# A change to a kernel

A Trainium2 kernel in raw Bass. Each change is traced through the code before it is run; then its result is given, and at the end why.

## The inputs

From the reference program:

~~~python
kernel_name = 'mk_vit_tower_cls_d1_tok_img768_r4_64a31e'
~~~

The reference program's inputs, by name, type and shape:

~~~text
x: float32 [4, 3, 512, 192]
cls_tok: float32 [1, 1, 192]
L0_tok_freq_bands: float32 [6]
L0_tok_W: float32 [192, 6912]
L0_attn_Wq: float32 [192, 64]
L0_attn_Wk: float32 [192, 64]
L0_attn_Wv: float32 [192, 192]
L0_attn_Wf: float32 [192, 64]
L0_attn_bf: float32 [64]
L0_attn_Wo: float32 [192, 192]
L0_attn_gamma: float32 [192]
L0_attn_beta: float32 [192]
L0_ffn_router_w: float32 [192, 8]
L0_ffn_w_gate: float32 [8, 192, 192]
L0_ffn_w_up: float32 [8, 192, 192]
L0_ffn_w_down: float32 [8, 192, 192]
L0_ffn_ws_gate: float32 [192, 768]
L0_ffn_ws_up: float32 [192, 768]
L0_ffn_ws_down: float32 [768, 192]
L0_ffn_sg_w: float32 [192, 1]
L0_ffn_sg_b: float32 [1]
~~~

## The kernel

This version passes the check below. Parts that the changes do not touch are left out, as marked.

~~~python
from contextlib import ExitStack
import numpy as np
import concourse.bass as bass
from concourse import mybir
F32 = mybir.dt.float32
F32R = mybir.dt.float32r
BF16 = mybir.dt.bfloat16
I32 = mybir.dt.int32
ALU = mybir.AluOpType
ACT = mybir.ActivationFunctionType
AX_X = mybir.AxisListType.X
P = 128
# ... lines 13 to 16 left out
DB = D - P
NF = 6
M = 64
NE = 8
HS = 768
NCS = HS // P
NT = T // P
J = C3 * D
JC = J // P
NG = 2 * JC + 1
SLOTS = 3
CLS = 2
NR = NE + 2
NTOK = B * T + CLS
NBLK = B * NT + 1
NQ = B * NCS
NQB = 19
NTILE = (2 * NTOK - NE) // P + NE
XD = D + DB
ROW = XD + 2
C_DEST, C_GATE = XD, XD + 1
GROUPS = (1, 2, 4, 5, 5, 5, 7, 5, 5)
NXS = 22
NYR = 4
EL = 4
EP = 8
SP_ = 2
LNS = 14
TOPS = 12
GSTEPS = 3
FX = 16
PSTEPS = 20
RSQRT_SEED = float(0x5F3759DF)
TWO_PI = float(np.float32(2.0 * np.pi))
HALF_PI = float(np.float32(0.5 * np.pi))
LN_EPS = 1e-5
DEN_EPS = 1e-6
MAX_ODDS = float(np.float32(1e6) - np.float32(1.0))
CLIP = 20.0
FAR = 1e30
TOK = ((0, 1), (2, 3))
DN0, RT, A0, A1, A2 = 3, 4, 5, 6, 7
XT, GU, HT, YB = (5, 6), (0, 2), 7, 1
CLS_UP = (5, 6, 7)
# ... lines 61 to 68 stand in the diff
                     ("rank", NE), ("o_a", D), ("o_b", D), ("dest", 2 * NBLK), ("iota", NTILE)):
    PACK[name_] = (sum(n for _, n in PACK.values()), cols_)
PACKED = sum(n for _, n in PACK.values())
def build(nc, xT, wT, lead, cls_tok, packed, wsa, wsb, wds, wea, web, wdea, wdeb, blank, slots, ydram, out):
    with ExitStack() as ctx:
        def sb(name, shape, dt=F32):
            return ctx.enter_context(nc.sbuf_tensor(name, shape, dt))
        def sem(name):
            return ctx.enter_context(nc.semaphore(name))
        with ExitStack() as first:
            w_tok = first.enter_context(nc.sbuf_tensor("w_tok", [P, NG, 2 * 3, D], F32))
            feat = first.enter_context(nc.sbuf_tensor("feat", [P, SLOTS, 6, T], F32))
            fx = first.enter_context(nc.sbuf_tensor("fx", [P, FX + (JC + 1) * T], F32))
        f_col = fx[:, 0:NF + 3]
        x = fx[:, FX:FX + (JC + 1) * T].rearrange("p (k t) -> p k t", t=T)
        e_hi, e_lo, e_b = (sb(n, [P, NE, 2 * D], F32R) for n in ("e_hi", "e_lo", "e_b"))
        sr = sb("sr", [P, 2, D])
        yr = sb("yr", [P, NYR, D])
        with ExitStack() as second:
            raw_a = second.enter_context(nc.sbuf_tensor("raw_a", [P, NE, 2 * D], F32))
            raw_b = second.enter_context(nc.sbuf_tensor("raw_b", [P, NE, 2 * D], F32))
        with ExitStack() as third:
            xs = third.enter_context(nc.sbuf_tensor("xs", [P, NXS, ROW], F32))
            wd_ea = third.enter_context(nc.sbuf_tensor("wd_ea", [P, NE, D], F32))
            wd_eb = third.enter_context(nc.sbuf_tensor("wd_eb", [P, NE, D], F32))
        yin = sb("yin", [P, 2, B, NT, D])
        pad = sb("pad", [P, SLOTS * 6 * T - 2 * B * NT * D + FX])
        s_ring = sb("s_ring", [P, 2, T])
        hid_ring = sb("hid_ring", [P, 3, T])
        pack = sb("pack", [P, PACKED])
        def part(name, lo=0, hi=P):
            c0, n = PACK[name]
            return pack[lo:hi, c0:c0 + n]
        wqk_a, wff_a, wv_a, wo_a, gb_a = (part(n) for n in ("qk_a", "ff_a", "v_a", "o_a", "gb_a"))
        wqk_b, wff_b, wv_b, wo_b = (part(n) for n in ("qk_b", "ff_b", "v_b", "o_b"))
        gb_b, neg_bf, sgb = part("gb_b", 0, DB), part("neg_bf"), part("sgb")
        ident, causal = part("ident"), part("causal")
        rank = part("rank")
        iota = part("iota", 0, 1)
        dest = part("dest").bitcast(I32).rearrange("p (c n) -> p c n", c=2)
        wr_raw = part("wr").rearrange("p (h n) -> p h n", h=2)
        wra_hi, wra_lo, wrb = (sb(n, [P, NR], F32R) for n in ("wra_hi", "wra_lo", "wrb"))
        qk_scale, p_sign = sb("qk_scale", [P, 1]), sb("p_sign", [P, 1])
        half_pi, warm = sb("half_pi", [P, 1]), sb("warm", [P, 1])
        one = sb("one", [P, 1])
# ... lines 114 to 124 left out
        with nc.sbuf_tensor("r", [P, 7, T], F32) as r:
# ... lines 126 to 136 left out
        with ExitStack() as fifth:
            fifth.enter_context(nc.sbuf_tensor("pad_x", [P, 4 * T], F32))
# ... lines 139 to 141 left out
        xn_c = sb("xn_c", [P, 1, D])
        xc = sb("xc", [P, 4, CLS], F32R)
        ht_cls = sb("ht_cls", [P, NCS * CLS])
        state = sb("state", [P, D + 1])
        s_c = sb("s_c", [P, 1])
        st, mv = sb("st", [P, NT, 6]), sb("mv", [P, NT, 2])
        ve, y, ya = sb("ve", [P, NT]), sb("y", [P, NT]), sb("ya", [P, NT])
        den, rden = sb("den", [P, NT]), sb("rden", [P, NT])
        lg, lg2 = sb("lg", [P, NT, NE + 1]), sb("lg2", [P, NT, NE])
        top = sb("top", [P, 4, NT])
        key = sb("key", [P, NT, NE])
        oh1, oh2 = sb("oh1", [P, NT + 1, NE]), sb("oh2", [P, NT + 1, NE])
        oh12 = sb("oh12", [P, NT + 1, NE], BF16)
        dz, ez, iz = sb("dz", [P, NT, 2]), sb("ez", [P, NT, 2]), sb("iz", [P, NT, 2])
        om, p2 = sb("om", [P, NT]), sb("p2", [P, NT])
        alpha = sb("alpha", [P, NBLK])
        rks = sb("rks", [P, NT + 2, NE])
        cnt, nbk, dold, nxt = sb("cnt", [P, NE]), sb("nbk", [P, NE]), sb("dold", [P, NE]), sb("nxt", [P, 1])
        aft, nba, new = sb("aft", [P, NE]), sb("nba", [P, NE]), sb("new", [P, NE])
        nbi = sb("nbi", [P, NE], I32)
        incl, excl, gap, dd = sb("incl", [P, NE]), sb("excl", [P, NE]), sb("gap", [P, NE]), sb("dd", [P, NE])
        th, base, grow = sb("th", [P, NE]), sb("base", [P, NE]), sb("grow", [P, NE])
        slot, past = sb("slot", [P, NT + 1, NE]), sb("past", [P, NT + 1, NE])
        sl1, sl2 = sb("sl1", [P, NT + 1, NE]), sb("sl2", [P, NT + 1, NE])
        posf = sb("posf", [P, NT + 1, 2])
        posi = sb("posi", [P, 2, NT + 1, 2], I32)
        em_z, em_r, em_w = sb("em_z", [1, NTILE, NE - 1]), sb("em_r", [1, NTILE]), sb("em_w", [1, NTILE])
        emap, emapi = sb("emap", [1, NTILE]), sb("emapi", [1, NTILE], I32)
        ps = ctx.enter_context(nc.psum_tensor("ps", [P, 8, 512], F32))
        R_E, R_PHI, R_S, R_P, R_C, R_QK, R_K = range(7)
        k_rows = r[:, 0, P:NT * P].rearrange("p (j m) -> p j m", m=P)
        states = spare[:, 2:4, :].rearrange("p i t -> p (i t)")[:, 0:(NT - 1) * (D + 1)].rearrange(
            "p (j d) -> p j d", d=D + 1)
        def at_of(a):
            return r[:, R_E:R_E + 1, 2 * P:3 * P] if a == 0 else r[:, 0:4, 0:P]
        def xt_b(a):
            return r[:, R_P, :] if a == 0 else spare[:, 0, :]
        names = """w_small ws_in wds_in wde_in cls_in blank_in split_hi split_done router_split consts_ok zeroed
            n_first r_first sin_first cos_first wt_first n_ready r_raw r_ready sin_ready tok_group
            h_ready ln_step xn_ready xpose1 xta_ready xtb_ready qk_psum f_psum v01_psum v23_psum v_ready
            e_ready ee_ready odds_ready oddsc_ready s_ready scan_ready c_ready p_ready phi_ready
            qk_ready k_in at_psum at_diag kt_psum kt_ready state_psum state_step state_ready av_psum den_ready rden_ready hh_ready hn_ready
            xpose2 nta_ready ntb_ready wo_psum h2_ready xn2_ready xpose3 xh_ready xl_ready
            lg_psum top_step dz_ready ez_ready gt_step oh_ready gates_ready rank_psum rk_ready pos_step slots_ready emap_ready
            payb_ready scat
            g_psum u_psum silu_ready hid_ready down_ready down_half out_ready
            eraw_in esplit_hi esplit_done rxt_psum rxh_ready rxl_ready rgu_psum rsilu_ready rhid_ready
            rht_psum rhtr_ready rdn_psum ry_ready hidt_zero
            gc_psum siluc_ready hidc_ready htc_psum htc_ready downc_ready sharedc_ready
            yc_in done_step last_half final_ready finalc_ready out_dma clsout_dma"""
        S = {n: sem(n) for n in names.split()}
        (w_small, ws_in, wds_in, wde_in, cls_in, blank_in, split_hi, split_done, router_split, consts_ok, zeroed,
         n_first, r_first, sin_first, cos_first, wt_first, n_ready, r_raw, r_ready, sin_ready, tok_group,
         h_ready, ln_step, xn_ready, xpose1, xta_ready, xtb_ready, qk_psum, f_psum, v01_psum, v23_psum, v_ready,
         e_ready, ee_ready, odds_ready, oddsc_ready, s_ready, scan_ready, c_ready, p_ready, phi_ready,
         qk_ready, k_in, at_psum, at_diag, kt_psum, kt_ready, state_psum, state_step, state_ready, av_psum, den_ready, rden_ready, hh_ready, hn_ready,
         xpose2, nta_ready, ntb_ready, wo_psum, h2_ready, xn2_ready, xpose3, xh_ready, xl_ready,
         lg_psum, top_step, dz_ready, ez_ready, gt_step, oh_ready, gates_ready, rank_psum, rk_ready, pos_step, slots_ready, emap_ready,
         payb_ready, scat,
         g_psum, u_psum, silu_ready, hid_ready, down_ready, down_half, out_ready,
         eraw_in, esplit_hi, esplit_done, rxt_psum, rxh_ready, rxl_ready, rgu_psum, rsilu_ready, rhid_ready,
         rht_psum, rhtr_ready, rdn_psum, ry_ready, hidt_zero,
         gc_psum, siluc_ready, hidc_ready, htc_psum, htc_ready, downc_ready, sharedc_ready,
         yc_in, done_step, last_half, final_ready, finalc_ready, out_dma, clsout_dma) = (S[n] for n in names.split())
        wt_in = [sem(f"wt_in{k}") for k in range(NG)]
        xc_in = [sem(f"xc_in{k}") for k in range(JC + 1)]
        xs_in = [sem(f"xs_in{g}") for g in range(len(GROUPS))]
        yscat = [sem(f"yscat{i}") for i in range(NYR)]
        y_in = [sem(f"y_in{b}") for b in range(B)]
        def width(a):
            cls = a == 0
            return (CLS, CLS, 1) if cls else (T, P, NT)
        def residual(a):
            return h_c[:, :, :] if a == 0 else H[:, a - 1, :, :]
        def normed(a):
            return xn_c if a == 0 else xn
        def payload(a, copy=0):
            t = pay_b if copy else pay_a[1 if a == 0 else a % 2]
            return t[0:CLS, NT:NT + 1, :] if a == 0 else t[:, 0:NT, :]
        def operands(a):
            if a == 0:
                return [xc[:, i, :] for i in range(4)]
            return [(X01, X23)[(a - 1) // 2][:, (a - 1) % 2, i, :] for i in range(4)]
        def choice(a):
            TP = width(a)[1]
            lo, hi = (NT, NT + 1) if a == 0 else (0, NT)
            return oh1[0:TP, lo:hi, :], oh2[0:TP, lo:hi, :]
        def alphas(a):
            TP = width(a)[1]
            return alpha[0:TP, NBLK - 1:NBLK] if a == 0 else alpha[0:TP, (a - 1) * NT:a * NT]
        def ranked(a):
            return NT + 1 if a == 1 else NT
        def scattered(a):
            return 16 * 2 * (a * NT + 1)
        def rank_place(a):
            return (RT, P) if a <= 2 else (A2, 0)
        def logit_bank(a):
            return A0 if a == B else RT
        def score_place(j):
            return ps[:, A2, j * P:(j + 1) * P]
        def gain_place(j):
            return ps[:, (A1, A1, A0)[j], (j % 2) * (D + 1):(j % 2 + 1) * (D + 1)]
        def state_at(i):
            return state[:, :] if i == 0 else states[:, i - 1, :]
        def x_block(k):
            return k // 2 if k < 2 * JC else JC
# ... lines 248 to 260 left out
        def _(sp):
            def load_x(b, k):
                sem_ = xc_in[k]
                if k < JC:
                    sp.dma_start(x[:, k, :], xT[b, k * P:(k + 1) * P, :]).then_inc(sem_, 16)
                else:
                    for half in range(2):
                        sp.dma_start(x[half * DB:(half + 1) * DB, k, :], xT[b, JC * P:J, :]).then_inc(sem_, 16)
            def load_wt(k):
                if k < 2 * JC:
                    j0 = (k // 2) * P
                    src = wT[j0:j0 + P, :, :].rearrange("j (c q i) o -> j c q (i o)", c=2, q=2)[:, :, k % 2, :]
                    sp.dma_start(w_tok[:, k, :, :].rearrange("p (c i) o -> p c (i o)", c=2), src).then_inc(wt_in[k], 16)
                else:
                    for half in range(2):
                        src = wT[JC * P:J, :, :].rearrange("j (c f) o -> j c f o", f=2)[:, :, half, :]
                        sp.dma_start(w_tok[half * DB:(half + 1) * DB, k, :, :], src).then_inc(wt_in[k], 16)
            sp.dma_start(fx[:, 0:FX + T], lead).then_inc(xc_in[0], 16)
            for c in range(2):
                src = wT[0:P, :, :].rearrange("j (c q i) o -> j c q (i o)", c=2, q=2)[:, c, 0, :]
                sp.dma_start(w_tok[:, 0, 3 * c:3 * c + 3, :].rearrange("p i o -> p (i o)"), src).then_inc(
                    (wt_first, wt_in[0])[c], 16)
            load_wt(1)
            sp.dma_start(pack[:, :], packed).then_inc(w_small, 16)
            for k in range(2, NG):
                if k % 2 == 0:
                    load_x(0, x_block(k))
                load_wt(k)
            sp.dma_start(raw_sa[:, :], wsa).then_inc(ws_in, 16)
            sp.dma_start(raw_sb[:, :], wsb).then_inc(ws_in, 16)
            def next_x(a):
                for k in range(JC + 1):
                    sp.wait_ge(r_ready, NG * a + min(2 * k + 2, NG))
                    load_x(a + 1, k)
            next_x(0)
            sp.dma_start(slots, blank).then_inc(blank_in, 16)
            sp.dma_start(w_down[:, :, :].rearrange("p c d -> p (c d)"), wds).then_inc(wds_in, 16)
            next_x(1)
            next_x(2)
            sp.wait_ge(tok_group, NG * B)
            for p in range(EL):
                cut = slice(p * NE // EL, (p + 1) * NE // EL)
                cols = slice(cut.start * 2 * D, cut.stop * 2 * D)
                sp.dma_start(raw_a[:, cut, :].rearrange("p e n -> p (e n)"), wea[:, cols]).then_inc(eraw_in, 16)
                sp.dma_start(raw_b[:, cut, :].rearrange("p e n -> p (e n)"), web[:, cols]).then_inc(eraw_in, 16)
            sp.wait_ge(esplit_done, EP)
            sp.dma_start(wd_ea[:, :, :].rearrange("p e d -> p (e d)"), wdea).then_inc(wde_in, 16)
            sp.dma_start(wd_eb[:, :, :].rearrange("p e d -> p (e d)"), wdeb).then_inc(wde_in, 16)
            sp.wait_ge(scat, scattered(B))
            s = 0
            for g, n in enumerate(GROUPS):
                if s >= NXS:
                    last = s + n - 1 - NXS
                    for i in range(NYR):
                        sp.wait_ge(yscat[i], 16 * (last // NYR + 1))
                sp.dma_start(xs[:, s % NXS:s % NXS + n, :],
                             slots[s * P:(s + n) * P, :].rearrange("(s p) c -> p s c", p=P)).then_inc(xs_in[g], 16)
                s += n
            for i in range(NYR):
                sp.wait_ge(yscat[i], 16 * len(range(i, NTILE, NYR)))
            for b in range(B):
                for c in range(2):
                    lo = c * NTOK + b * T
                    sp.dma_start(yin[:, c, b, :, :],
                                 ydram[lo:lo + T, :].rearrange("(i p) d -> p i d", p=P)).then_inc(y_in[b], 16)
            for c in range(2):
                lo = c * NTOK + B * T
                sp.dma_start(y_cls[:, c, :], ydram[lo:lo + CLS, :]).then_inc(yc_in, 16)
            def store(b):
                sp.wait_ge(final_ready, b + 1)
                sp.dma_start(out[b, 1:T + 1, :].rearrange("(i p) d -> p i d", p=P), H[:, b, :, :]).then_inc(out_dma, 16)
            for b in range(B - 1):
                store(b)
            for half, ready in enumerate((last_half, final_ready)):
                sp.wait_ge(ready, (1, B)[half])
                t0 = half * NT // 2
                sp.dma_start(out[B - 1, 1 + t0 * P:1 + (t0 + NT // 2) * P, :].rearrange("(i p) d -> p i d", p=P),
                             H[:, B - 1, t0:t0 + NT // 2, :]).then_inc(out_dma, 16)
            sp.wait_ge(out_dma, 16 * (B + 1))
            sp.wait_ge(clsout_dma, 16 * B)
        @block.gpsimd
        def _(pool):
            def rounds(a, k):
                q = NG * a + k
                if not (q < SLOTS):
                    pool.wait_ge(tok_group, q - SLOTS + 1)
                pool.wait_ge(xc_in[x_block(k)], x_parts(k) * (a + 1))
                for i in range(3):
                    fi = f_index(k, i)
                    ins = pool.tensor_scalar(feat[:, k % SLOTS, i, :].bitcast(I32), x[:, x_block(k), :],
                                             f_col[:, fi:fi + 1], 1.0, ALU.mult, ALU.mult)
                    if q == 0 and i < 2:
                        ins.then_inc(n_first, 1)
                ins.then_inc(n_ready, 1)
            def second_payload(a):
                pool.wait_ge(xn2_ready, a + 1)
                if a >= 2:
                    pool.wait_ge(scat, scattered(a - 1))
                for a_ in ((0, 1) if a == 1 else (a,)):
                    TP, nt = width(a_)[1:]
                    b0 = NBLK - 1 if a_ == 0 else (a_ - 1) * NT
                    one_, two_ = payload(a_), payload(a_, 1)
                    pool.tensor_copy(two_[:, :, 0:XD], one_[:, :, 0:XD])
                    for c, p_ in enumerate((one_, two_)):
                        ins = pool.tensor_copy(p_[:, :, C_DEST].bitcast(I32), dest[0:TP, c, b0:b0 + nt])
                ins.then_inc(payb_ready, 1)
            def scatter(a, t):
                if t == 0:
                    pool.wait_ge(blank_in, 16)
                    pool.wait_ge(payb_ready, a)
                    pool.wait_ge(gates_ready, a + 1)
                    pool.wait_ge(slots_ready, a)
                TP = CLS if t == NT else P
                for c in range(2):
                    idx = posi[0:TP, a % 2, t, c:c + 1]
                    pool.indirect_dma_start(slots, bass.IndirectOffsetOnAxis(ap=idx, axis=0),
                                            (pay_a[a % 2], pay_b)[c][0:TP, t, :], None).then_inc(scat, 16)
            def y_scatter(s):
                pool.wait_ge(ry_ready, s + 1)
                idx = xs[:, s % NXS, C_DEST:C_DEST + 1].bitcast(I32)
                pool.indirect_dma_start(ydram, bass.IndirectOffsetOnAxis(ap=idx, axis=0),
                                        yr[:, s % NYR, :], None).then_inc(yscat[s % NYR], 16)
            for b in range(B):
                for k in range(NG):
                    rounds(b, k)
                    if b >= 2:
                        if k == 1:
                            second_payload(b - 1)
# ... lines 389 to 397 stand in the diff
            for s in range(NTILE):
                y_scatter(s)
        @block.scalar
        def _(act):
            def sines(a, k, halves=(0, 1)):
                q = NG * a + k
                if q == 0:
                    for i in range(3):
                        act.wait_ge(r_raw, i + 1)
                        ins = act.activation(feat[:, 0, i, :], feat[:, 0, 3 + i, :], ACT.Sin, scale=TWO_PI)
                        ins.then_inc((sin_first, sin_ready)[i // 2], 1)
                    for lo, hi, folded, done in ((3, 4, r_first, cos_first), (4, 6, r_ready, sin_ready)):
                        act.wait_ge(folded, 1)
                        act.activation(feat[:, 0, lo:hi, :], feat[:, 0, lo:hi, :], ACT.Sin, bias=half_pi[:, :],
                                       scale=-TWO_PI).then_inc(done, 1)
                    halves = ()
                if 0 in halves:
                    act.wait_ge(r_ready, q + 1)
                    act.activation(feat[:, k % SLOTS, 0:3, :], feat[:, k % SLOTS, 0:3, :], ACT.Sin,
                                   scale=TWO_PI).then_inc(sin_ready, 1)
                if 1 in halves:
                    act.activation(feat[:, k % SLOTS, 3:6, :], feat[:, k % SLOTS, 3:6, :], ACT.Sin,
                                   bias=half_pi[:, :], scale=-TWO_PI).then_inc(sin_ready, 1)
            def take_h(b):
                act.wait_ge(tok_group, NG * (b + 1))
                if b == 0:
                    act.wait_ge(split_done, SP_)
                for i in range(2):
                    ins = act.activation(H[:, b, 2 * i:2 * i + 2, :].rearrange("p a b -> p (a b)"),
                                         ps[:, TOK[b % 2][i], 0:2 * D], ACT.Copy)
                ins.then_inc(h_ready, 1)
            def attn1(a):
                W, TP, nt = width(a)
                act.wait_ge(xpose1, a + 1)
                act.activation(xt_a[:, 0:W], ps[:, A0, 0:W], ACT.Copy).then_inc(xta_ready, 1)
            def take_v(a, i):
                W, TP, nt = width(a)
                if i == 0:
                    act.wait_ge(v01_psum, a + 1)
                else:
                    act.wait_ge(v23_psum, a)
                n = min(2, nt)
                ins = act.activation(v[0:TP, 2 * i:2 * i + n, 0:D],
# ... lines 441 to 502 left out
            def split_hi_piece(p):
                act.wait_ge(ws_in, 32)
                n = NCS * 2 * P // SP_
                cut, cols = slice(p * NCS // SP_, (p + 1) * NCS // SP_), slice(p * n, (p + 1) * n)
                act.activation(wa_hi[:, cut, :, :].rearrange("p c t n -> p (c t n)"), raw_sa[:, cols], ACT.Copy)
                act.activation(wb[:, cut, :, :].rearrange("p c t n -> p (c t n)"), raw_sb[:, cols],
                               ACT.Copy).then_inc(split_hi, 1)
            def expert_hi(p):
                act.wait_ge(eraw_in, 32 * EL)
                cut = slice(p * NE // EP, (p + 1) * NE // EP)
                act.activation(e_hi[:, cut, :].rearrange("p e n -> p (e n)"),
                               raw_a[:, cut, :].rearrange("p e n -> p (e n)"), ACT.Copy)
                act.activation(e_b[:, cut, :].rearrange("p e n -> p (e n)"),
                               raw_b[:, cut, :].rearrange("p e n -> p (e n)"), ACT.Copy).then_inc(esplit_hi, 1)
            def tile_high(s):
                act.wait_ge(rxt_psum, s + 1)
                if s >= 2:
                    act.wait_ge(rgu_psum, s - 1)
                act.activation(xhr[:, s % 2, :], ps[:, XT[s % 2], 0:2 * P], ACT.Copy).then_inc(rxh_ready, 1)
            def tile_silu(s):
                act.wait_ge(rgu_psum, s + 1)
                if s >= 2:
                    act.wait_ge(rhid_ready, s - 1)
                act.activation(sr[:, s % 2, :], ps[:, GU[s % 2], 0:D], ACT.Silu).then_inc(rsilu_ready, 1)
# ... lines 527 to 583 left out
            for q in range(NQB):
# ... lines 585 to 608 left out
                for p in range(EP):
                    if Q_HI[p] == q:
# ... lines 611 to 627 left out
        def _(dve):
            def layernorm(src, dst, a, which, TP, nt, done, twice=False, parts=(0, 1, 2)):
# ... lines 630 to 651 left out
                if 2 in parts:
                    for i in range(nt):
                        ins = dve.tensor_scalar(dst[0:TP, i, 0:D], src[0:TP, i, 0:D], mv[0:TP, i, 0:1],
                                                y[0:TP, i:i + 1], ALU.subtract, ALU.mult)
                        if twice:
                            ins = dve.tensor_scalar(dst[0:TP, i, D:XD], src[0:TP, i, P:D], mv[0:TP, i, 0:1],
                                                    y[0:TP, i:i + 1], ALU.subtract, ALU.mult)
                    ins.then_inc(done, 1)
            def remainders(a, k):
# ... lines 661 to 663 left out
                for i in range(3):
                    fi = f_index(k, i)
                    ins = dve.scalar_tensor_tensor(feat[:, s, i, :], x[:, x_block(k), :], f_col[:, fi:fi + 1],
                                                   feat[:, s, i, :].bitcast(I32), ALU.mult, ALU.subtract)
# ... lines 668 to 671 left out
            def first_remainders():
                for i in range(3):
                    dve.wait_ge((n_first, n_ready)[i // 2], (i + 1, 1)[i // 2])
                    dve.scalar_tensor_tensor(feat[:, 0, 3 + i, :], x[:, 0, :], f_col[:, i:i + 1],
                                             feat[:, 0, i, :].bitcast(I32), ALU.mult, ALU.subtract).then_inc(r_raw, 1)
# ... lines 677 to 688 left out
            def attn1(a):
                W, TP, nt = width(a)
                dve.wait_ge(xpose1, a + 1)
                dve.tensor_copy(xt_b(a)[DB:P, 0:W], ps[0:DB, A1, 0:W]).then_inc(xtb_ready, 1)
# ... lines 693 to 766 left out
            def attn6(a):
                W, TP, nt = width(a)
                dve.wait_ge(xpose2, a + 1)
                dve.tensor_scalar(xt_b(a)[DB:P, 0:W], ps[0:DB, A2, 0:W], gb_b[:, 0:1], gb_b[:, 1:2], ALU.mult,
# ... lines 771 to 788 left out
            def attn8(a):
# ... lines 790 to 792 left out
                dve.tensor_tensor(xl_a_, ps[:, A2, 0:W], xh_a_.bitcast(F32), ALU.subtract)
                dve.tensor_tensor(xl_b_, ps[:, A1, 0:W], xh_b_.bitcast(F32), ALU.subtract).then_inc(xl_ready, 1)
            def router(a):
# ... lines 796 to 821 left out
                dve.tensor_tensor(dz[0:TP, 0:nt, 0], top[0:TP, 2, 0:nt], top[0:TP, 0, 0:nt], ALU.subtract)
# ... lines 823 to 844 left out
            def places(a, parts=(0, 1, 2)):
# ... lines 846 to 854 left out
                if 0 in parts:
# ... lines 856 to 860 left out
                    next_(dve.tensor_tensor(new[:, :], nba[:, :], nbk[:, :], ALU.subtract))
                    next_(dve.tensor_tensor_scan(incl[:, :], one[:, 0:1].to_broadcast([P, NE]), new[:, :],
                                                 nxt[:, 0:1], ALU.mult, ALU.add))
                    next_(dve.tensor_tensor(excl[:, :], incl[:, :], new[:, :], ALU.subtract))
                    dve.scalar_tensor_tensor(th[:, :], nbk[:, :], float(P), cnt[:, :], ALU.mult, ALU.subtract)
                    dve.scalar_tensor_tensor(base[:, :], cnt[:, :], -1.0, dold[:, :], ALU.add, ALU.add)
                    next_(dve.tensor_tensor(gap[:, :], excl[:, :], nbk[:, :], ALU.subtract))
                    next_(dve.scalar_tensor_tensor(dd[:, :], gap[:, :], float(P), dold[:, :], ALU.mult, ALU.subtract))
# ... lines 869 to 875 left out
                    dve.tensor_reduce(posf[:, 0:n, 0], sl1[:, 0:n, :], AX_X, ALU.add)
                    next_(dve.tensor_reduce(posf[:, 0:n, 1], sl2[:, 0:n, :], AX_X, ALU.add))
                    if a >= 3:
                        dve.wait_ge(scat, scattered(a - 2))
                    ins = dve.tensor_copy(posi[:, a % 2, 0:n, :], posf[:, 0:n, :])
                    ins.then_inc(slots_ready, 1)
                    next_(dve.tensor_copy(cnt[:, :], aft[:, :]))
                if 2 in parts:
                    wide_t = iota.unsqueeze(2).to_broadcast([1, NTILE, NE - 1])
                    firsts = excl[0:1, 1:NE].unsqueeze(1).to_broadcast([1, NTILE, NE - 1])
                    dve.tensor_copy(nbk[:, :], nba[:, :])
                    dve.tensor_copy(nxt[:, :], incl[:, NE - 1:NE])
                    dve.tensor_scalar(em_w[:, :], iota, incl[0:1, NE - 1:NE], -float(NE - 1), ALU.is_ge, ALU.mult)
                    dve.tensor_tensor(em_z[:, :, :], wide_t, firsts, ALU.is_ge)
                    next_(dve.scalar_tensor_tensor(grow[:, :], new[:, :], 0.0, dd[:, :], ALU.is_gt, ALU.mult))
                    next_(dve.tensor_tensor(dold[:, :], dold[:, :], grow[:, :], ALU.add))
                    next_(dve.tensor_reduce(em_r[:, :], em_z[:, :, :], AX_X, ALU.add))
                    next_(dve.tensor_tensor(emap[:, :], emap[:, :], em_w[:, :], ALU.add))
                    next_(dve.tensor_tensor(emap[:, :], emap[:, :], em_r[:, :], ALU.add))
                    if a == B:
                        dve.tensor_copy(emapi[:, :], emap[:, :]).then_inc(emap_ready, 1)
            def hidden(q):
                dve.wait_ge(u_psum, q + 1)
                dve.wait_ge(silu_ready, q + 1)
                if q >= 3:
                    dve.wait_ge(down_ready, q - 2)
                dve.tensor_tensor(hid_ring[:, q % 3, :], s_ring[:, q % 2, :], ps[:, shared_bank(q, 1), :],
                                  ALU.mult).then_inc(hid_ready, 1)
            def finish(f):
                dve.wait_ge(down_ready, NCS * (f + 1))
                for t in range(NT):
                    h_ = H[:, f, t, :]
                    ins = dve.scalar_tensor_tensor(h_, ps[:, DN0 + t // 2, (t % 2) * D:(t % 2 + 1) * D],
                                                   alpha[:, f * NT + t:f * NT + t + 1], h_, ALU.mult, ALU.add)
                ins.then_inc(out_ready, 1)
            def split_piece(p):
                n = NCS * 2 * P // SP_
                cut, cols = slice(p * NCS // SP_, (p + 1) * NCS // SP_), slice(p * n, (p + 1) * n)
                dve.wait_ge(split_hi, p + 1)
                dve.tensor_tensor(wa_lo[:, cut, :, :].rearrange("p c t n -> p (c t n)"), raw_sa[:, cols],
                                  wa_hi[:, cut, :, :].rearrange("p c t n -> p (c t n)").bitcast(F32), ALU.subtract)
                low = wb[DB:P, cut, :, :].rearrange("p c t n -> p (c t n)")
                dve.tensor_tensor(low, raw_sb[DB:P, cols], low.bitcast(F32), ALU.subtract).then_inc(split_done, 1)
            def expert_lo(p):
                cut = slice(p * NE // EP, (p + 1) * NE // EP)
                dve.wait_ge(esplit_hi, p + 1)
                dve.tensor_tensor(e_lo[:, cut, :].rearrange("p e n -> p (e n)"),
                                  raw_a[:, cut, :].rearrange("p e n -> p (e n)"),
                                  e_hi[:, cut, :].rearrange("p e n -> p (e n)").bitcast(F32), ALU.subtract)
                low = e_b[DB:P, cut, :].rearrange("p e n -> p (e n)")
                dve.tensor_tensor(low, raw_b[DB:P, cut, :].rearrange("p e n -> p (e n)"), low.bitcast(F32),
                                  ALU.subtract).then_inc(esplit_done, 1)
            def tile_low(s):
                dve.wait_ge(rxh_ready, s + 1)
                if s >= 2:
                    dve.wait_ge(rgu_psum, s - 1)
                dve.tensor_tensor(xlr[:, s % 2, :], ps[:, XT[s % 2], 0:2 * P], xhr[:, s % 2, :].bitcast(F32),
                                  ALU.subtract).then_inc(rxl_ready, 1)
            def tile_hidden(s):
                dve.wait_ge(rsilu_ready, s + 1)
                if s >= 2:
                    dve.wait_ge(rht_psum, s - 1)
                dve.tensor_tensor(hidt[:, s % 2, 0:D], sr[:, s % 2, :], ps[:, GU[s % 2], D:2 * D],
                                  ALU.mult).then_inc(rhid_ready, 1)
            def tile_out(s):
                dve.wait_ge(rdn_psum, s + 1)
                if s >= NYR:
                    dve.wait_ge(yscat[s % NYR], 16 * (s // NYR))
                dve.tensor_scalar(yr[:, s % NYR, :], ps[:, YB, 0:D], xs[:, s % NXS, C_GATE:C_GATE + 1], None,
                                  ALU.mult).then_inc(ry_ready, 1)
            def cls_hidden(n):
                dve.wait_ge(siluc_ready, n + 1)
                u = ps[0:CLS, CLS_UP[n], :].rearrange("p (j h m) -> p j h m", j=2, h=2)
                dve.tensor_tensor(hid_cls[:, n, :, :], s_cls[:, n, :, :], u[:, :, 1, :], ALU.mult).then_inc(hidc_ready, 1)
            def cls_hidden_t():
                dve.wait_ge(htc_psum, 1)
                dve.tensor_copy(ht_cls[:, :], ps[:, CLS_UP[0], 0:NCS * CLS]).then_inc(htc_ready, 1)
            def cls_shared():
                dve.wait_ge(downc_ready, 1)
                dve.scalar_tensor_tensor(h_c[:, 0, :], ps[0:CLS, CLS_UP[1], 0:D], alphas(0)[:, 0:1], h_c[:, 0, :],
                                         ALU.mult, ALU.add).then_inc(sharedc_ready, 1)
                dve.wait_ge(sharedc_ready, 1)
            def flat(t):
                return t.rearrange("p i d -> p (i d)")
            def combine(b):
                dve.wait_ge(y_in[b], 32)
                if b < B - 1:
                    dve.wait_ge(out_ready, b + 1)
                h_ = flat(H[:, b, :, :])
                dve.tensor_tensor(h_, h_, flat(yin[:, 0, b, :, :]), ALU.add).then_inc(done_step, 1)
                dve.wait_ge(done_step, b + 1)
                ins = dve.tensor_tensor(h_, h_, flat(yin[:, 1, b, :, :]), ALU.add)
                if b < B - 1:
                    ins.then_inc(final_ready, 1)
                else:
# ... lines 971 to 1011 left out
            dve.tensor_tensor(wra_lo[:, :], wr_raw[:, 0, :], wra_hi[:, :].bitcast(F32), ALU.subtract)
            dve.tensor_tensor(wrb[DB:P, :], wr_raw[DB:P, 1, :], wrb[DB:P, :].bitcast(F32),
                              ALU.subtract).then_inc(router_split, 1)
# ... lines 1015 to 1029 left out
            dve.memset(spare[0:DB, 0, :], 0.0)
# ... lines 1031 to 1069 left out
            for q in range(NQB):
# ... lines 1071 to 1108 left out
                for p in range(EP):
                    if Q_LO[p] == q:
                        expert_lo(p)
# ... lines 1112 to 1147 left out
        def _(pe):
# ... lines 1149 to 1173 left out
            def attn1(a):
# ... lines 1175 to 1179 left out
                for i in range(nt):
                    ins = pe.transpose(ps[0:DB, A1, i * P:(i + 1) * P], xn_[:, i, P:D], ident)
# ... lines 1182 to 1206 left out
            def attn3(a):
# ... lines 1208 to 1217 left out
                for j in range(nt):
                    c = slice(j * P, j * P + TP)
# ... lines 1220 to 1244 left out
            def attn6(a):
# ... lines 1246 to 1250 left out
                for i in range(nt):
                    ins = pe.transpose(ps[0:DB, A2, i * P:(i + 1) * P], xn_[:, i, P:D], ident)
# ... lines 1253 to 1275 left out
            def router(a):
# ... lines 1277 to 1282 left out
                for i in range(nt):
                    o, c = ps[0:TP, logit_bank(a), 16 * i:16 * i + NR], slice(i * P, i * P + TP)
# ... lines 1285 to 1313 left out
            def up_one(q, i):
# ... lines 1315 to 1318 left out
                if i == 1 and q >= 1:
                    pe.wait_ge(silu_ready, q)
                if q in (1, 2) and bank in TOK[1]:
                    pe.wait_ge(h_ready, B)
                if NQB <= q < NQB + 2:
                    if bank == YB:
                        pe.wait_ge(ry_ready, NTILE)
                    else:
                        pe.wait_ge(rhid_ready, NTILE - (NTILE - 1 - GU.index(bank)) % 2)
                xh_a_, xl_a_, xh_b_, xl_b_ = operands(f + 1)
                product(ps[:, bank, :], c, i, xh_a_, xl_a_, xh_b_, xl_b_).then_inc((g_psum, u_psum)[i], 1)
            def up(q):
                up_one(q, 0)
                up_one(q, 1)
            def down(q):
                f, c = q // NCS, q % NCS
                pe.wait_ge(hid_ready, q + 1)
                if q == 0:
                    pe.wait_ge(h_ready, B)
                    pe.wait_ge(dz_ready, B)
                    pe.wait_ge(wds_in, 16)
                if c == 0 and f >= 1:
                    pe.wait_ge(out_ready, f)
                for t in range(NT):
                    ins = pe.matmul(ps[:, DN0 + t // 2, (t % 2) * D:(t % 2 + 1) * D],
                                    hid_ring[:, q % 3, t * P:(t + 1) * P], w_down[:, c, :],
                                    start=(c == 0 and t % 2 == 0), stop=(c == NCS - 1), skip_group_check=True)
                    if q == NQ - 1 and t == NT // 2 - 1:
                        ins.then_inc(down_half, 1)
                ins.then_inc(down_ready, 1)
            def tile_x(s):
                if s == sum(GROUPS[0:group_of(s)]):
                    pe.wait_ge(xs_in[group_of(s)], 16)
                if s >= 2:
                    pe.wait_ge(rxl_ready, s - 1)
                pe.transpose(ps[:, XT[s % 2], 0:P], xs[:, s % NXS, 0:P], ident)
                pe.transpose(ps[:, XT[s % 2], P:2 * P], xs[:, s % NXS, P:XD], ident).then_inc(rxt_psum, 1)
            def tile_up(s, e):
                o = ps[:, GU[s % 2], 0:2 * D]
                def of(w):
                    return w[:, bass.ds(e, 1), :].rearrange("p e n -> p (e n)")
                pe.wait_ge(rxh_ready, s + 1)
                pe.wait_ge(rxl_ready, s + 1)
                if s == 0:
                    pe.wait_ge(esplit_done, EP)
                    pe.wait_ge(silu_ready, NQB)
                if s >= 2:
                    pe.wait_ge(rhid_ready, s - 1)
                xh, xl = xhr[:, s % 2, :], xlr[:, s % 2, :]
                pe.matmul(o, xh[:, 0:P], of(e_hi), start=True, stop=False)
                pe.matmul(o, xh[:, 0:P], of(e_lo), start=False, stop=False)
                pe.matmul(o, xl[:, 0:P], of(e_hi), start=False, stop=False)
                pe.matmul(o, xh[:, P:2 * P], of(e_b), start=False, stop=False)
                pe.matmul(o, xl[:, P:2 * P], of(e_b), start=False, stop=True).then_inc(rgu_psum, 1)
            def tile_hidden_t(s):
                pe.wait_ge(rhid_ready, s + 1)
                if s == 0:
                    pe.wait_ge(hidt_zero, 1)
                if s >= 1:
                    pe.wait_ge(rhtr_ready, s)
                pe.transpose(ps[:, HT, 0:P], hidt[:, s % 2, 0:P], ident)
                pe.transpose(ps[:, HT, P:2 * P], hidt[:, s % 2, P:2 * P], ident).then_inc(rht_psum, 1)
            def tile_down(s, e):
                pe.wait_ge(rhtr_ready, s + 1)
                if s >= 1:
                    pe.wait_ge(ry_ready, s)
                if s == 0:
                    pe.wait_ge(wde_in, 32)
                o = ps[:, YB, 0:D]
                pe.matmul(o, htr[:, s % 2, 0:P], wd_ea[:, bass.ds(e, 1), :].rearrange("p e n -> p (e n)"),
                          start=True, stop=False)
                pe.matmul(o, htr[:, s % 2, P:2 * P], wd_eb[:, bass.ds(e, 1), :].rearrange("p e n -> p (e n)"),
                          start=False, stop=True).then_inc(rdn_psum, 1)
            def cls_up():
                pe.wait_ge(rxl_ready, NTILE)
                pe.wait_ge(rhtr_ready, NTILE)
                xh_a_, xl_a_, xh_b_, xl_b_ = operands(0)
                for n in range(3):
                    o = ps[0:CLS, CLS_UP[n], :]
                    def of(w):
                        return w[:, 2 * n:2 * n + 2, :, :].rearrange("p c t n -> p (c t n)")
                    pe.matmul(o, xh_a_, of(wa_hi), start=True, stop=False)
                    pe.matmul(o, xh_a_, of(wa_lo), start=False, stop=False)
                    pe.matmul(o, xl_a_, of(wa_hi), start=False, stop=False)
                    pe.matmul(o, xh_b_, of(wb), start=False, stop=False)
                    pe.matmul(o, xl_b_, of(wb), start=False, stop=True).then_inc(gc_psum, 1)
            def cls_hidden_t():
                pe.wait_ge(hidc_ready, 3)
                for c in range(NCS):
                    ins = pe.transpose(ps[:, CLS_UP[0], CLS * c:CLS * (c + 1)], hid_cls[:, c // 2, c % 2, :],
# ... lines 1409 to 1518 left out
def kernel(x, cls_tok, L0_tok_freq_bands, L0_tok_W, L0_attn_Wq, L0_attn_Wk, L0_attn_Wv, L0_attn_Wf, L0_attn_bf,
# ... lines 1520 to 1532 left out
    for name, w in (("qk", qk), ("ff", ff), ("v", np.asarray(L0_attn_Wv)), ("o", np.asarray(L0_attn_Wo))):
        put(name + "_a", w[0:P])
        put(name + "_b", w[P:D], DB)
# ... lines 1536 to 1557 left out
    wde[:, 0], wde[0:DB, 1] = wd_[0:P], wd_[P:D]
    fr = np.asarray(L0_tok_freq_bands)
    lead = np.zeros((P, FX + T), np.float32)
    for half in range(2):
        lead[half * DB:(half + 1) * DB, 0:NF + 3] = np.concatenate([fr, fr[half::2]])
# ... lines 1563 to 1588 left out
~~~

## The check

Each version is built for the chip and then run in the instruction-level simulator with its race detector on. The run must end, and the outputs must be finite and agree with the reference within bounds. A version can fail by a data race, a semaphore race, a deadlock, NaN or inf, wrong values, a read of memory that it has not written, or a refusal by the build. The simulator fills memory that was never written with NaN and refuses most reads of bytes that still belong to an earlier tile.

## Change 1, to the kernel above

~~~diff
--- before.py
+++ after.py
@@ -61,8 +61,9 @@
 AV_BANK, WO_BANK = (A2, A1), (A1, A0)
 Q_X1, Q_QKV, Q_V23, Q_SCORES, Q_AV, Q_X2, Q_WO, Q_X3, Q_LG, Q_RK = 1, 2, 3, 4, 5, 7, 8, 10, 11, 12
 Q_LN2, Q_LN3 = Q_X2 - 1, Q_X3 - 1
-Q_HI = (4, 4, 4, 7, 7, 9, 10, 10)
-Q_LO = (5, 5, 5, 8, 8, 10, 11, 11)
+Q_HI = (4, 4, 5, 5, 6, 9, 10, 10)
+Q_LO = (None, None, None, None, 7, 10, 11, 11)
+POOL_LO = 4
 PACK = {}
 for name_, cols_ in (("ident", P), ("causal", P), ("qk_a", 2 * M), ("qk_b", 2 * M), ("ff_a", 2 * M), ("ff_b", 2 * M),
                      ("v_a", D), ("v_b", D), ("neg_bf", 1), ("gb_a", 2), ("gb_b", 2), ("wr", 2 * NR), ("sgb", 1),
@@ -389,9 +390,20 @@
                         for t in {6: (0,), 7: (1, 2), 8: (3, 4)}.get(k, ()):
                             if t < ranked(b - 1):
                                 scatter(b - 1, t)
+            def expert_lo(p):
+                cut = slice(p * NE // EP, (p + 1) * NE // EP)
+                pool.wait_ge(esplit_hi, p + 1)
+                pool.tensor_tensor(e_lo[:, cut, :].rearrange("p e n -> p (e n)"),
+                                   raw_a[:, cut, :].rearrange("p e n -> p (e n)"),
+                                   e_hi[:, cut, :].rearrange("p e n -> p (e n)").bitcast(F32), ALU.subtract)
+                low = e_b[DB:P, cut, :].rearrange("p e n -> p (e n)")
+                pool.tensor_tensor(low, raw_b[DB:P, cut, :].rearrange("p e n -> p (e n)"), low.bitcast(F32),
+                                   ALU.subtract).then_inc(esplit_done, 1)
             second_payload(B - 1)
             for t in range(ranked(B - 1)):
                 scatter(B - 1, t)
+            for p in range(POOL_LO):
+                expert_lo(p)
             second_payload(B)
             for t in range(ranked(B)):
                 scatter(B, t)
~~~

### Trace

1. The diff, hunk by hunk.
- Hunk 1: `Q_HI` moves the ScalarE `expert_hi` pieces 2, 3, 4 from steps 4, 7, 7 to 5, 5, 6. `Q_LO` becomes `None` for pieces 0 to 3 and moves piece 4 from step 8 to 7. `POOL_LO = 4` is new. Touches `esplit_hi`, `esplit_done`, `e_hi`, `e_lo`, `e_b`, `raw_a`, `raw_b`.
- Hunk 2, first part: a GpSimd `expert_lo` with two `tensor_tensor` subtractions, a wait on `esplit_hi` and an increment of `esplit_done`.
- Hunk 2, second part: pieces 0 to 3 are issued on GpSimd between `scatter(B - 1, t)` and `second_payload(B)`.

2. Sizes and cuts. `TOK = ((0, 1), (2, 3))` with `H[:, b, 2 * i:2 * i + 2, :]` for i in 0, 1 gives NT = 4 and T = 512. `next_x(0)` to `next_x(2)` give B = 4. `hi:P` slices such as `wb[DB:P]` and two halves of DB filling 128 partitions give DB = 64, D = 192. Check: NTOK = 2050, NTILE = (4100 − 8) // 128 + 8 = 39, and `GROUPS` sums to 39. With NE = EP = 8, `cut` is expert p alone: 384 columns per piece.

3. Is every piece done once? `Q_LO[p] == q` is false for `None`, so VectorE runs pieces 4, 5, 6, 7 at steps 7, 10, 11, 11, all below NQB = 19. GpSimd runs 0 to 3. `esplit_done` receives 4 + 4 = 8 increments, and EP = 8. On ScalarE the order of `expert_hi` stays 0, 1 (step 4), 2, 3 (step 5), 4 (step 6), 5 (step 9), 6, 7 (step 10), so `esplit_hi` reaches p + 1 when piece p's second copy completes.

4. Can different increments meet a wait on `esplit_done`? Two engines now increment it. The printed waits are `sp.wait_ge(esplit_done, EP)` and `pe.wait_ge(esplit_done, EP)` in `tile_up` at s = 0. Both ask for 8, the full total, so only all eight increments together meet them. No printed line waits for a partial value. `esplit_hi` has one producer and now two waiting engines, at values 1 to 4 (GpSimd) and 5 to 8 (VectorE); each value names one increment.

5. Who writes what GpSimd reads? For p = 0: `raw_a[:, 0]` and `raw_b[64:128, 0]` come from the SP DMAs counted by `eraw_in`; ScalarE waits `eraw_in >= 32 * EL` = 128, the total of 8 DMAs, and then increments `esplit_hi`. GpSimd waits `esplit_hi >= 1`, so the loads are ordered through ScalarE. `e_hi[:, 0]` and `e_b[:, 0]` are written by the two activations before that increment. The same holds for p = 3 with `esplit_hi >= 4`. ScalarE meanwhile writes later experts, which are disjoint columns.

6. Neighbours on GpSimd. The first subtraction writes `e_lo[:, p]`; the second reads `raw_b` and `e_b[64:128, p]` and writes the latter in place, element for element. Neither reads the other's output, so the warning of the Trainium skill, "GPSIMD Engine Reference", that consecutive Pool instructions are no barrier between the Q7 cores does not reach this pair. The preceding scatters read `pay_a`, `pay_b`, `posi`; the following copies touch `pay_a`, `pay_b`, `dest`. None is an expert buffer by name. Whether the payload tiles alias these bytes is in lines left out.

7. Aliased memory. `e_hi`, `e_lo`, `e_b` are allocated after the `first` stack closes, so they lie over `w_tok`: 8 × 384 × 4 = 12288 bytes each. The new GpSimd write to `e_lo` must follow the last TensorE read of `w_tok`. The chain is `sp.wait_ge(tok_group, NG * B)`, the raw loads, `eraw_in`, `esplit_hi`, the GpSimd wait; it closes. `raw_a` and `raw_b` (24576 bytes) are reused by `xs`, `wd_ea`, `wd_eb`; `xs` needs 22 × 258 × 4 = 22704 bytes, so both `xs` and `wd_ea` overlap them. SP issues those loads after `sp.wait_ge(esplit_done, EP)`, which includes the four GpSimd increments. The increment sits only on the second instruction; that page states an instruction completes when reads and writes are done on all eight cores, and each core works through its share in order, so the first subtraction is finished by then.

8. Deadlock? GpSimd now blocks on `esplit_hi >= 4`, given at ScalarE step 5, before `second_payload(4)` and `scatter(4, t)`. A cycle needs ScalarE up to step 5 to depend on those. `second_payload(4)` itself waits `xn2_ready >= 5`, which by `Q_LN3 = 9` belongs to about step 9, and the scatter waits `slots_ready >= 4`, after `Q_RK = 12`. The passing version could therefore never have had ScalarE step 5 depend on them. In the other direction, GpSimd reaches `expert_lo` after `scatter(3, t)`, which waits `gates_ready >= 4` and `slots_ready >= 3`. Those come from VectorE, which lost waits on `esplit_hi` and now waits `esplit_hi >= 5` at step 7, met at ScalarE step 6. ScalarE's piece 4 needs only `eraw_in`, already met at step 4. The loop bodies are left out; the printed waits form no cycle.

9. Removed waits on VectorE. `esplit_hi >= 1, 2, 3` at step 5 are gone, and `>= 4, 5` at step 8 becomes `>= 5` at step 7. They ordered VectorE after ScalarE's steps 4 and 7. The printed VectorE functions (`hidden`, `attn1`, `attn6`, `finish`) carry their own waits, such as `silu_ready >= q + 1`.

10. Are the operands legal on GpSimd? All are SBUF; none is PSUM. In the first subtraction all three start at partition 0; in the second all three cover partitions 64 to 127, cores 4 to 7. The inputs are float32, through `.bitcast(F32)` for `e_hi` and `e_b`. The outputs `e_lo` and `low` are float32r, and no other printed GpSimd instruction writes that type. The Trainium skill does not say whether a GpSimd `tensor_tensor` may write float32r, nor how it rounds. This point stays open: the printed lines show no refusal. For the values, the remainder raw − hi is a small fp32 difference, and any rounding applied to it is a small fraction of an already small term.

11. Weighing. No printed line shows a fault. Counts match (step 3), both waits on the shared semaphore ask for the total (step 4), and no cycle appears (step 8). The riskiest new access is the GpSimd read of `raw_a` and `raw_b` against the loads of `wd_ea` and `xs` into the same bytes; `sp.wait_ge(esplit_done, EP)` closes it. What remains possible ranks as follows: a refusal of the float32r output at build, then an objection to two producers on `esplit_done`. The forecast is that the version passes.

Verdict before the run: it passes the check (chance of passing: 70 in 100).

### Result

The version failed with a data race.

~~~text
RaceCondition: Serialization hazard (Pool instruction with Q7 core 4 reading SBUF partitions 64-79 then Pool instruction with Q7 core 0 reading SBUF partitions 64-79): the earlier instruction is Pool instruction #152 and engine Pool is only synchronized with Pool instructions through #143 when the current instruction issues; two Q7 cores both reading, or both writing, the same 16 SBUF partitions at the same time can corrupt data and hang the Pool engine (seen on trn2 hardware). Make the Pool engine wait for the earlier instruction's completion before it issues the current one.
Earlier instruction:
I-454 :  PL TensorTensor wait:S[esplit_hi]>=1 out=[dt.float32r@e_lo_set:[[3072, 128], [1, 384]]] in=[dt.float32@raw_a_set:[[3072, 128], [1, 384]], dt.float32@e_hi_set:[[3072, 128], [1, 384]]] op=AluOpType.subtract 
Current instruction:
I-455 :  PL TensorTensor out=[dt.float32r@e_b_set+196608:[[3072, 64], [1, 384]]] in=[dt.float32@raw_b_set+196608:[[3072, 64], [1, 384]], dt.float32@e_b_set+196608:[[3072, 64], [1, 384]]] op=AluOpType.subtract  update:S[esplit_done]++1
~~~

## Trying a fix

Step 6 cleared the pair by data alone, and step 10 gave the second subtraction to cores 4 to 7. The message counts cores from an operand's start partition. I-454 (#152) spans partitions 0 to 127, so core 4 reads 64-79. I-455 starts at `DB` = 64, so core 0 reads 64-79. Pool is synchronized only through #143, likely the last payload copy before eight scatters, and no wait parts the pair. The two-part `expert_lo` on `pool` set this off. The same slip recurs from each `low` to the next piece's full subtraction, and from the last `low` to the copies of `second_payload(B)`. A repair that keeps both parts on GpSimd has to supply a completion wait or an explicit drain at every change of start partition. Running all `low` parts first and all full parts last leaves one change inside the block, and the copies after it start at 0 as well. Waiting on `esplit_done` would be ambiguous, since VectorE also increments it, so a wait at that one change needs its own semaphore.

~~~diff
--- before.py
+++ after.py
@@ -205,4 +205,5 @@
          gc_psum, siluc_ready, hidc_ready, htc_psum, htc_ready, downc_ready, sharedc_ready,
          yc_in, done_step, last_half, final_ready, finalc_ready, out_dma, clsout_dma) = (S[n] for n in names.split())
+        pool_low = sem("pool_low")
         wt_in = [sem(f"wt_in{k}") for k in range(NG)]
         xc_in = [sem(f"xc_in{k}") for k in range(JC + 1)]
@@ -391,12 +392,15 @@
                             if t < ranked(b - 1):
                                 scatter(b - 1, t)
-            def expert_lo(p):
+            def expert_low_b(p):
                 cut = slice(p * NE // EP, (p + 1) * NE // EP)
                 pool.wait_ge(esplit_hi, p + 1)
+                low = e_b[DB:P, cut, :].rearrange("p e n -> p (e n)")
+                pool.tensor_tensor(low, raw_b[DB:P, cut, :].rearrange("p e n -> p (e n)"), low.bitcast(F32),
+                                   ALU.subtract).then_inc(pool_low, 1)
+            def expert_low_a(p):
+                cut = slice(p * NE // EP, (p + 1) * NE // EP)
                 pool.tensor_tensor(e_lo[:, cut, :].rearrange("p e n -> p (e n)"),
                                    raw_a[:, cut, :].rearrange("p e n -> p (e n)"),
-                                   e_hi[:, cut, :].rearrange("p e n -> p (e n)").bitcast(F32), ALU.subtract)
-                low = e_b[DB:P, cut, :].rearrange("p e n -> p (e n)")
-                pool.tensor_tensor(low, raw_b[DB:P, cut, :].rearrange("p e n -> p (e n)"), low.bitcast(F32),
+                                   e_hi[:, cut, :].rearrange("p e n -> p (e n)").bitcast(F32),
                                    ALU.subtract).then_inc(esplit_done, 1)
             second_payload(B - 1)
@@ -404,5 +408,8 @@
                 scatter(B - 1, t)
             for p in range(POOL_LO):
-                expert_lo(p)
+                expert_low_b(p)
+            pool.wait_ge(pool_low, POOL_LO)
+            for p in range(POOL_LO):
+                expert_low_a(p)
             second_payload(B)
             for t in range(ranked(B)):
~~~

`pool_low` >= 4 is met only by all four `low` completions, so the full subtractions start after them. The entry into the block follows the wait on `payb_ready` in `scatter(B - 1, 0)`, and the exit changes no start partition. `esplit_done` still totals 8, and its Pool increments now follow both kinds of write. One semaphore is added. The main risk is a race or a semaphore objection that the first message hid, resting on left-out lines; passing is likely. Chance of passing: 84 in 100.

The patched version failed with a data race.

~~~text
RaceCondition: Serialization hazard (Pool instruction with Q7 core 4 reading SBUF partitions 64-79 then Pool instruction with Q7 core 0 reading SBUF partitions 64-79): the earlier instruction completes at semaphore $177 >= 416 and engine Pool has only waited for $177 >= 288 when the current instruction issues; two Q7 cores both reading, or both writing, the same 16 SBUF partitions at the same time can corrupt data and hang the Pool engine (seen on trn2 hardware). Make the Pool engine wait for the earlier instruction's completion before it issues the current one.
Earlier instruction:
[cut]
~~~

### A second try, on top of the first

The pair of the first message is gone, but the patch fell short. It put a `low` part, which starts at partition 64, directly behind the scatters and took the wait on `payb_ready` as enough. The new message is cut after "Earlier instruction:", but its numbers name it. `scattered(2)` = 32 * 9 = 288 is what `second_payload(B - 1)` waits for. `scattered(3)` = 32 * 13 = 416 is reached with the last of the eight `indirect_dma_start` of `scatter(B - 1, t)`, which start at partition 0, so core 4 reads 64-79. The first `low` reads 64-79 with core 0. In the first order a full subtraction starting at 0 stood between them. What was missing is a wait for the scatters before the first `low`. `second_payload(B)` makes this very wait later, so making it earlier asks for nothing new.

~~~diff
--- before.py
+++ after.py
@@ -407,4 +407,5 @@
             for t in range(ranked(B - 1)):
                 scatter(B - 1, t)
+            pool.wait_ge(scat, scattered(B - 1))
             for p in range(POOL_LO):
                 expert_low_b(p)
~~~

At that place exactly 26 scatters have been issued, and 26 * 16 = 416, so the wait counts them all and cannot block on a later one. Every earlier Pool instruction is then complete: the copies through `payb_ready`, the scatters through `scat`. Behind the `low` parts stands the `pool_low` wait, and everything after it starts at partition 0. The remaining risk is a fault in left-out lines that these messages hid; passing is likely. Chance of passing: 87 in 100.

The patched version passed the check.

The run confirms that the order low parts, `pool_low`, full parts passes once the scatters are complete; the patched version was not run on a chip. The patch cures the fault: each change of start partition now stands behind a completion wait. It gives up the overlap of scatters and subtractions, and the first full part now waits for `esplit_hi` >= 4. The first try's reading of the entry through `payb_ready` was false: scatters follow that wait. The full subtraction that stood between the scatters and the first `low` in the first order was no protection either: no wait for `scat` >= 416 stood before that `low`.

## Why change 1 failed

The deciding rule comes from the message: two Q7 cores both reading, or both writing, the same 16 partitions at the same time is a hazard, even on different tensors. The Trainium skill, "GPSIMD Engine Reference", supports the overlap in time, since a core moves on once its own share is done. In the passing kernel both subtractions stood on VectorE, and the printed GpSimd compute operands start at partition 0, so each partition kept its core.

The second run adds that an earlier `indirect_dma_start` issued from GpSimd counts too; the message as printed is cut before the instruction, but its counts 288 and 416 fit only the scatters. Its completion is counted on `scat`, so a wait on the payload copies in front of it does not cover it.

The message reports corruption and hangs seen on trn2; a chip was not run.

The trace in hindsight. Step 6 visited the pair and closed it wrongly: "Neither reads the other's output, so the warning ... does not reach this pair." It assumed that only a read of another core's write matters. It also looked at the preceding scatters for shared buffers alone, although no wait parted them from the first `low` in change 1 either; the second message reports that pair. Step 10 added "partitions 64 to 127, cores 4 to 7", which is false. The printed code showed the sign: the subtraction on `raw_b[DB:P, cut, :]` and `low` is the only printed GpSimd compute instruction whose operands do not start at partition 0. Step 11's "No printed line shows a fault" is therefore false, and its ranking of what could still fail leaves this hazard out.

Step 7's "each core works through its share in order, so the first subtraction is finished by then" was not tested: the messages do not speak of it, and the patched version gives both kinds of subtraction their own increments. Step 7 also lists `wd_eb` as reusing `raw_a` and `raw_b`, but `xs` and `wd_ea` (22704 + 6144 bytes) already run past their 24576 bytes. Step 2's "`hi:P` slices" is no printed name, though DB = 64 holds. Step 10's doubt on float32r was empty: the build accepted it. So was step 11's doubt on two producers: the patched version keeps both on `esplit_done` and passes.

To carry over. When instructions move to GpSimd, compare the start partition and partition count of each with its GpSimd neighbours, indirect DMAs included. Where two of them both read, or both write, the same partitions but start at different ones, look for a completion wait between them, even if they share no tensor.
